# A change to a kernel

A Trainium2 kernel in raw Bass. Each change is traced through the code before it is run; then its result is given, and at the end why.

## The inputs

From the reference program:

~~~python
kernel_name = 'mk_macaron_d1_jaxref_r8_966d9e'
~~~

The reference program's inputs, by name, type and shape:

~~~text
L0_attn_hidden_states: float32 [16, 256, 128]
L0_attn_Wq: float32 [128, 128]
L0_attn_Wk: float32 [128, 128]
L0_attn_Wv: float32 [128, 128]
L0_attn_Wb: float32 [128, 4]
L0_attn_conv_q_w: float32 [128, 4]
L0_attn_conv_k_w: float32 [128, 4]
L0_attn_conv_v_w: float32 [128, 4]
L0_attn_ms_w3: float32 [128, 3]
L0_attn_ms_w15: float32 [128, 15]
L0_attn_ms_w31: float32 [128, 31]
L0_attn_kernel_mix_w: float32 [96, 32]
L0_attn_channel_mixer_w: float32 [128, 128]
L0_attn_fusion_w1: float32 [140, 256]
L0_attn_fusion_b1: float32 [256]
L0_attn_fusion_w2: float32 [256, 12]
L0_attn_fusion_b2: float32 [12]
L0_attn_o_norm_w: float32 [32]
L0_attn_Wo: float32 [128, 128]
L0_ffn_gate_w: float32 [8, 128]
L0_ffn_wi_gate: float32 [8, 512, 128]
L0_ffn_wi_up: float32 [8, 512, 128]
L0_ffn_wo: float32 [8, 128, 512]
~~~

## The kernel

This version passes the check below. Parts that the changes do not touch are left out, as marked.

~~~python
from contextlib import ExitStack
import numpy as np
import concourse.bass as bass
from concourse import mybir
F32 = mybir.dt.float32
F32R = mybir.dt.float32r
BF16 = mybir.dt.bfloat16
U32 = mybir.dt.uint32
ALU = mybir.AluOpType
ACT = mybir.ActivationFunctionType
AX = mybir.AxisListType
P = 128
BATCH, SEQ, D = 16, 256, 128
H, DH = 4, 32
CHUNK = 32
NT = BATCH * SEQ // P
TPP = 4
NPAIR = NT // TPP
# ... lines 19 to 21 left out
E, TOPK, F = 8, 2, 512
CAP = int(BATCH * SEQ / E * 1.25)
SLOTS = E * CAP
CT = CAP // P
HALF = CAP // 2
# ... lines 27 to 34 left out
GRP = 8
YB = NT
SEQS = GRP * P // SEQ
HALVES = 2
HCH = NCH // HALVES
# ... lines 40 to 43 left out
NGRP = NT // GRP
# ... lines 45 to 50 left out
C_TRASH = C_TOKEN + NT
C_END = C_TRASH + 2 * CT
ROW = D + 1 + TOPK
WIDE = ROW + D
NX = 4
OPEN_TILES = 3
SPARE = 2 * CT * P
NTOK = BATCH * SEQ
APART = 2 * NTOK
NL = SLOTS // P
S_LANE, S_BASE, S_ROW, S_TILE = 0, P, P + NL, P + NL + 1
# ... lines 62 to 68 stand in the diff
    c[:, C_ID:C_ID + P] = np.eye(P)
    c[:, C_HEAD:C_HEAD + H] = p[:, None] // DH == np.arange(H)[None, :]
    e = np.arange(CHUNK)
    c[:, C_NEG:C_NEG + CHUNK] = -1.0 * (e[None, :] < p[:, None] % CHUNK)
    c[:, C_INC:C_INC + CHUNK] = p[:, None] % CHUNK <= e[None, :]
    c[:, C_IOTA:C_IOTA + E] = np.arange(E)
    c[:, C_TOKEN:C_TOKEN + NT] = p[:, None] + P * np.arange(NT)[None, :] - APART
    c[:, C_TRASH:C_END] = NTOK + p[:, None] + P * np.arange(2 * CT)[None, :]
    return c
def spot_constants():
# ... lines 79 to 82 left out
    c[:, S_TILE:S_END] = P * np.arange(NT)
# ... lines 84 to 87 left out
def bc(ap, shape):
    return ap.to_broadcast(list(shape))
# ... lines 90 to 92 left out
    def sb(self, name, shape, dt=F32):
        return self.ctx.enter_context(self.nc.sbuf_tensor(name, list(shape), dt))
    def ps(self, name, shape, dt=F32):
        return self.ctx.enter_context(self.nc.psum_tensor(name, list(shape), dt))
    def sem(self, name):
        return self.ctx.enter_context(self.nc.semaphore(name))
class Raw:
# ... lines 100 to 132 left out
    def folding(self, pool, k, folded):
        w31 = lambda lag: self.ms31[:, LAGS - 1 - lag:LAGS - lag]
        head = lambda h: slice(h * DH, h * DH + DH)
        wide = lambda ap: bc(ap.unsqueeze(2), [P, H, DH])
# ... lines 137 to 215 left out
    def __init__(self, eng, sem, base=0):
        self.eng, self.sem, self.base, self.n = eng, sem, base, 0
# ... lines 218 to 221 left out
def scatter(pool, k, io, j, sent):
    pool.indirect_dma_start(io.queue, bass.IndirectOffsetOnAxis(ap=k.slot[:, j, 1:2], axis=0),
                            k.xn[:, j, :], None, bounds_check=SLOTS - 1, oob_is_err=False).then_inc(sent, 16)
# ... lines 225 to 227 left out
def gather(pool, table, index, dst, got):
    pool.indirect_dma_start(dst, None, table, bass.IndirectOffsetOnAxis(ap=index, axis=0)).then_inc(got, 16)
# ... lines 230 to 234 left out
def find_spots(dve, link, place, base, lane):
    link(dve.tensor_scalar(base, place, -(P - 1) / 2.0, ROUND, ALU.add, ALU.add))
    link(dve.tensor_scalar(base, base, -ROUND, None, ALU.add))
    link(dve.tensor_tensor(lane, place, base, ALU.subtract))
def mark_spots(dve, link, k, g, base, lane, by_lane, by_base, spots, marked):
    dve.tensor_tensor(by_lane, bc(k.spots[:, S_LANE:S_LANE + P].unsqueeze(1), [P, GRP, P]),
                      bc(lane.unsqueeze(2), [P, GRP, P]), ALU.is_equal)
    link(dve.tensor_tensor(by_base, bc(k.spots[:, S_BASE:S_BASE + NL].unsqueeze(1), [P, GRP, NL]),
                           bc(base.unsqueeze(2), [P, GRP, NL]), ALU.is_equal))
    dve.tensor_scalar(spots[:, :, 0, :], by_base, k.spots[:, S_ROW:S_ROW + 1], None, ALU.mult)
    dve.tensor_tensor(spots[:, :, 1, :], by_base,
                      bc(k.spots[:, S_TILE + g * GRP:S_TILE + (g + 1) * GRP].unsqueeze(2), [P, GRP, NL]),
# ... lines 247 to 255 left out
                            bounds_check=NTOK - 1, oob_is_err=False).then_inc(stored, 16)
def route(nc, io, keep, raw):
    k = keep
    with ExitStack() as ctx:
# ... lines 260 to 267 stand in the diff
        hot = sb("hot", [P, GRP, TOPK, E], BF16)
        seen = [sb(f"seen{i}", [P, 1, TOPK * E], BF16) for i in range(2)]
        more = sb("more", [P, TOPK * E])
        prod, pos = sb("prod", [P, GRP * TOPK, E]), sb("pos", [P, GRP, TOPK])
        place, valid = sb("place", [P, NT, TOPK]), sb("valid", [P, NT, TOPK])
        warm = sb("warm", [P, 2 * P], BF16)
        gap, ratio, share = sb("gap", [P, NT]), sb("ratio", [P, NT]), sb("share", [P, NT, TOPK])
# ... lines 275 to 277 left out
        tri = sb("tri", [P, 2 * P])
        ptr = m.ps("r1_ptr", [P, 2, 512])
        pidle = m.ps("r1_pidle", [P, 512])
        plog = [m.ps(f"r1_plog{i}", [P, 512]) for i in range(2)]
        ppos, plist, pbase = (m.ps("r1_" + n, [P, 512]) for n in ("ppos", "plist", "pbase"))
        chain = sem("chain")
        xgot, cleared, cgot, wiped = [sem(f"xgot{i}") for i in range(NGRP)], sem("cleared"), sem("cgot"), sem("wiped")
        sgot, later = sem("sgot"), sem("later")
        summed, centred = sem("summed"), sem("centred")
        varied, rooted, factored, normed = sem("varied"), sem("rooted"), sem("factored"), sem("normed")
# ... lines 288 to 293 stand in the diff
        block = ctx.enter_context(nc.Block(no_gpsimd_drain=True))
        @block.sync
        def _(sp):
            x = io.x.rearrange("(n p) d -> p n d", p=P)
            def keep_rows(g):
                sp.wait_ge(normed, g + 1)
                sp.dma_start(table_rows(io.table, g), k.xn[:, own(g), :]).then_inc(k.tabled, 16)
            sp.dma_start(k.x[:, own(0), :], x[:, own(0), :]).then_inc(xgot[0], 16)
            sp.dma_start(k.const[:], io.const).then_inc(cgot, 16)
            sp.dma_start(k.gate[:], io.gate).then_inc(cgot, 16)
            sp.dma_start(tri[:], io.tri).then_inc(cgot, 16)
            for g in range(1, NGRP):
                sp.dma_start(k.x[:, own(g), :], x[:, own(g), :]).then_inc(xgot[g], 16)
# ... lines 307 to 319 left out
            keep_rows(2)
            keep_rows(3)
            sp.wait_ge(later, 16 * (len(loads) + 2))
        @block.vector
# ... lines 324 to 336 stand in the diff
                dve.scalar_tensor_tensor(k.gate[:], plist[:, 0:E], -1.0 / D, k.gate[:], ALU.mult, ALU.add).then_inc(centred, 1)
# ... lines 338 to 345 stand in the diff
                for j in range(GRP):
                    last = dve.max(top[:, g * GRP + j, :], logit[:, j, :])
                link(last)
                for j in range(GRP):
                    last = dve.max_index(index[:, j, :], top[:, g * GRP + j, :], logit[:, j, :])
                last.then_inc(ranked, 1)
            def one_hot(g):
                dve.wait_ge(ranked, g + 1)
                link(dve.tensor_tensor(
                    hot[:], bc(k.const[:, C_IOTA:C_IOTA + E].unsqueeze(1).unsqueeze(1), [P, GRP, TOPK, E]),
                    bc(index[:, :, 0:TOPK].unsqueeze(3), [P, GRP, TOPK, E]), ALU.is_equal))
                dve.sem_inc(counted, 1)
            def tally(g):
                link(dve.tensor_reduce(more[:], hot[:].rearrange("p a b c -> p (b c) a"), AX.X, ALU.add))
                link(dve.tensor_tensor(k.count[:], k.count[:], more[:], ALU.add))
                dve.tensor_copy(seen[(g + 1) % 2][:, 0, :], k.count[:])
            def assign(g):
                dve.wait_ge(placed, g + 1)
                link(dve.tensor_tensor(prod[:], ppos[:, 0:GRP * TOPK * E].rearrange("p (a b) -> p a b", b=E),
                                       hot[:].rearrange("p a b c -> p (a b) c"), ALU.mult))
                link(dve.tensor_reduce(pos[:].rearrange("p a b -> p (a b)"), prod[:], AX.X, ALU.add))
                dve.tensor_scalar(valid[:, own(g), :], pos[:], float(CAP), None, ALU.is_lt)
                link(dve.scalar_tensor_tensor(place[:, own(g), :], index[:, :, 0:TOPK], float(CAP), pos[:],
                                              ALU.mult, ALU.add))
                link(dve.scalar_tensor_tensor(place[:, own(g), :], place[:, own(g), :], -float(SLOTS), valid[:, own(g), :],
                                              ALU.add, ALU.mult))
                dve.tensor_scalar(k.slot[:, own(g), :], place[:, own(g), :], float(SLOTS), None, ALU.add).then_inc(slotted, 1)
            def mark(g):
                if not g:
                    dve.wait_ge(sgot, 16)
                find_spots(dve, link, place[:, own(g), 0], base[:], lane[:])
                behind(dve, listed, g)
                mark_spots(dve, link, k, g, base[:], lane[:], by_lane[:], by_base[:], spots[:], marked)
            dve.memset(warm[:], 0.0).then_inc(warmed, 1)
            for i, eps in enumerate((LN_EPS, L2_EPS, RMS_EPS)):
                last = dve.memset(k.eps[:, i:i + 1], eps)
            last.then_inc(warmed, 1)
            dve.memset(seen[0][:], 0.0)
# ... lines 384 to 419 stand in the diff
            mark(3)
            dve.wait_ge(listed, NGRP)
            link(dve.tensor_copy(found[:], plist[:, 0:NL]))
            dve.tensor_tensor(k.inv[:], found[:], plist[:, NL:2 * NL], ALU.add).then_inc(indexed, 1)
            dve.wait_ge(based, 1)
            dve.tensor_copy(raw.base[:].rearrange("p a b -> p (a b)"), pbase[:, 0:3 * D])
            dve.wait_ge(powered, 1)
            link(dve.tensor_scalar(gap[:], ratio[:], 1.0, None, ALU.add))
            link(dve.reciprocal(share[:, :, 0], gap[:]))
            link(dve.tensor_tensor(share[:, :, 1], share[:, :, 0], ratio[:], ALU.mult))
            dve.scalar_tensor_tensor(k.share[:], share[:], 0.5, valid[:], ALU.mult, ALU.mult)
# ... lines 431 to 438 stand in the diff
                    last = act.activation(k.xn[:, j, 0:D], k.x[:, j, :], ACT.Identity, bias=offset[:, j:j + 1],
                                          scale=rstd[:, j:j + 1])
                last.then_inc(normed, 1)
            def keep(g):
                for n in range(2):
                    act.wait_ge(turned, g * 2 + n + 1)
                    act.activation(xT[:, n * 512:n * 512 + 512], ptr[:, n, :], ACT.Copy).then_inc(evac, 1)
            act.wait_ge(warmed, 2)
            act.activation(ratio[:, 0:3], k.eps[:], ACT.Sqrt)
# ... lines 448 to 461 stand in the diff
        @block.tensor
        def _(pe):
            def turn(g):
                pe.wait_ge(xgot[g], 16)
                for n in range(2):
                    behind(pe, evac, 2 * g + n - 1 if g else 0)
                    for j in range(4):
                        mm = pe.transpose(ptr[:, n, j * P:j * P + P], k.x[:, g * GRP + n * 4 + j, :],
                                          k.const[:, C_ID:C_ID + P])
                    mm.then_inc(turned, 1)
            def score(g):
                if not g:
# ... lines 474 to 482 stand in the diff
                pe.matmul(ppos[:, 0:GRP * TOPK * E], k.upper[:], flat, start=True, stop=False)
                for j in range(GRP - 1):
                    pe.matmul(ppos[:, (j + 1) * TOPK * E:GRP * TOPK * E], k.ones[:],
                              bc(flat[:, j:j + 1, :], [P, GRP - 1 - j, TOPK * E]), start=False, stop=False)
                pe.matmul(ppos[:, 0:GRP * TOPK * E], k.ones[:], bc(seen[g % 2][:], [P, GRP, TOPK * E]),
                          start=False, stop=True).then_inc(placed, 1)
            def list_spots(g):
                pe.wait_ge(marked, g + 1)
                for j in range(GRP):
                    at = g * GRP + j
                    mm = pe.matmul(plist[:, 0:2 * NL], by_lane[:, j, :], spots[:, j, :, :].rearrange("p t a -> p (t a)"),
                                   start=(at == 0), stop=(at == NT - 1))
# ... lines 495 to 499 left out
            pe.matmul(plist[:, 0:E], tri[:, P:2 * P], k.gate[:], start=True, stop=True).then_inc(summed, 1)
# ... lines 501 to 518 left out
            count(2)
            keep_clock(pe, k, pidle, 12)
            list_spots(2)
            count(3)
            keep_clock(pe, k, pidle, 10)
            list_spots(3)
            pe.wait_ge(mgot, 16 * H)
            raw.mix(pe, k, pbase).then_inc(based, 1)
            keep_clock(pe, k, pidle, 18)
        @block.gpsimd
        def _(pool):
            pool.memset(raw.blank[:], 0.0).then_inc(wiped, 1)
            pool.memset(raw.mixT[:], 0.0).then_inc(wiped, 1)
            pool.memset(raw.w1s[:], 0.0).then_inc(wiped, 1)
            pool.memset(raw.w1t[:], 0.0).then_inc(wiped, 1)
            pool.wait_ge(cleared, 16 * CLEARS)
            for j in range(EARLY):
# ... lines 536 to 561 left out
def experts(nc, io, keep, name, raw=None, spent=None):
    k = keep
    with ExitStack() as ctx:
        m = Memory(nc, ctx)
        sem = lambda s: m.sem(f"{name}_{s}")
        sb = lambda s, shape, dt=F32: m.sb(f"{name}_{s}", shape, dt)
# ... lines 568 to 570 left out
        token = sb("token", [P, TOPK * E, CT], U32)
        factor = None if raw else sb("factor", [P, TOPK * E, CT])
        xhi, xlo = ([sb(f"x{n}{i}", [P, CAP], F32R) for i in range(2)] for n in ("hi", "lo"))
        whi, wlo = ([sb(f"w{n}{i}", [P, 2, F], F32R) for i in range(2)] for n in ("hi", "lo"))
        sg = [sb(f"sg{i}", [P, HALF]) for i in range(2)]
        hid = [sb(f"hid{i}", [P, FT, CAP]) for i in range(2)]
# ... lines 577 to 582 left out
        xgot = [sem(f"xgot{i}") for i in range(NX)]
# ... lines 584 to 594 left out
        NQ = TOPK * E
# ... lines 596 to 598 left out
        TURN_AT = lambda q: 1 if q else 5
        REST_AT = 1
        SPLIT_AT = (3, 5)
        EVAC_AT = (3, 4, 5, 6, 7)
# ... lines 603 to 609 stand in the diff
        def rows_of(q):
            return xs[q % NX]
        def picked_in(buffer, end):
            return len([p for p in range(1, end) if p % NX == buffer])
# ... lines 614 to 639 left out
        def _(sp):
            def load_rows(q):
                c, e = divmod(q, E)
                if q == E:
                    sp.wait_ge(queued, 16 * NT)
                rows_read(sp, q - NX)
                if not c:
                    sp.dma_start(rows_of(q), io.line[e * CAP:(e + 1) * CAP, :].rearrange(
                        "(s p) d -> p s d", p=P)).then_inc(xgot[q % NX], 16)
                    return
                sp.dma_start(rows_of(q)[:, :, 0:ROW], io.queue[e * CAP:(e + 1) * CAP, :].rearrange(
                    "(s p) d -> p s d", p=P)).then_inc(xgot[q % NX], 16)
# ... lines 652 to 660 left out
            def store(q):
                c, e = divmod(q, E)
                sp.wait_ge(rready, CT * (q + 1))
                sp.dma_start(io.rows[e * CAP:(e + 1) * CAP, :].rearrange("(s p) d -> p s d", p=P),
# ... lines 665 to 669 left out
            else:
                sp.wait_ge(k.lined, 16 * NT)
# ... lines 672 to 697 left out
        def _(pe):
            def turn(q, part):
                if q >= LINED:
                    pe.wait_ge(xgot[q % NX], rows_got(q))
                elif q:
                    pe.wait_ge(picked[q % NX], rows_got(q))
                behind(pe, xsplit, 2 * q - 1 + part if q else 0)
# ... lines 705 to 713 left out
            def down(tile):
                q, s = divmod(tile, CT)
                par = q % 2
                if s == 0:
                    pe.wait_ge(hidden, NB * q + (NB if q < LAST else FT))
                    behind(pe, dgot[par], 16 * (q // 2))
                if q == LAST and s == 2:
                    pe.wait_ge(hidden, NB * q + NB)
                behind(pe, rready, tile - 1)
# ... lines 723 to 726 left out
            def gate_up(q, n):
                par = q % 2
                c, f = divmod(n, FT)
                behind(pe, hidden, NB * q + n - 1)
# ... lines 731 to 741 left out
            for q in range(NQ):
                pe.wait_ge(wsplit, 2 * q + 2)
                for n in range(NB):
# ... lines 745 to 754 left out
                    elif q and q < LAST and n in DOWN_AT:
                        down(CT * (q - 1) + DOWN_AT.index(n))
# ... lines 757 to 759 left out
        def _(act):
            def high_rows(q, part):
                act.wait_ge(turned, 2 * q + part + 1)
                cols = slice(FIRST_PART, CAP) if part else slice(0, FIRST_PART)
                act.activation(xhi[q % 2][:, cols], pt[:, part, 0:cols.stop - cols.start], ACT.Copy).then_inc(evac, 1)
            def high(q, i):
# ... lines 766 to 768 left out
                act.activation(whi[par][:, i, :], w[par][:, i, :], ACT.Copy).then_inc(rounded, 1)
# ... lines 770 to 772 left out
            for q in range(NQ):
                for n in range(NB):
                    act.wait_ge(gued, 2 * (q * NB + n) + 1)
                    act.activation(sg[n % 2][:], pg[n % 2][:, 0:HALF], ACT.Silu).then_inc(silued, 1)
                    if q + 1 < NQ and n in SPLIT_AT:
                        high(q + 1, SPLIT_AT.index(n))
# ... lines 779 to 784 left out
        def _(dve):
# ... lines 786 to 789 left out
            def low_rows(q, half):
                par = q % 2
                cols = slice(FIRST_PART, CAP) if half else slice(0, FIRST_PART)
                dve.wait_ge(evac, 2 * q + half + 1)
                if half and q // E in BY_TOKEN:
                    index(q)
                dve.tensor_tensor(xlo[par][:, cols], pt[:, half, 0:cols.stop - cols.start], xhi[par][:, cols],
                                  ALU.subtract).then_inc(xsplit, 1)
            def evacuate(tile):
# ... lines 799 to 806 left out
                elif q < E:
                    dve.scalar_tensor_tensor(rows[q % NR][:, s, :], down_bank(tile), factor[:, q, s:s + 1],
                                             rows_of(q)[:, s, ROW:WIDE], ALU.mult, ALU.add).then_inc(rready, 1)
                else:
                    dve.tensor_scalar(rows[q % NR][:, s, :], down_bank(tile), factor[:, q, s:s + 1], None,
                                      ALU.mult).then_inc(rready, 1)
            def index(q):
                row = rows_of(q)
                if raw:
                    dve.tensor_scalar(token[:, q, :], row[:, :, D], float(APART), None, ALU.add).then_inc(indexed, 1)
                else:
                    dve.tensor_copy(factor[:, q, :], row[:, :, D + 1 + q // E])
                    spare = C_TRASH + q % 2 * CT
                    dve.scalar_tensor_tensor(token[:, q, :], row[:, :, D], float(2 * APART),
# ... lines 821 to 824 left out
            for q in range(NQ):
                for n in range(NB):
# ... lines 827 to 833 left out
                    elif q and q < LAST and n in EVAC_AT:
                        evacuate(CT * (q - 1) + EVAC_AT.index(n))
                    if not q and n == REST_AT:
                        low_rows(0, 1)
                    if q + 1 < NQ and n in ROWS_AT(q):
                        low_rows(q + 1, ROWS_AT(q).index(n))
                    if q + 1 < NQ and n in SPLIT_AT:
                        low_weights(q + 1, SPLIT_AT.index(n))
# ... lines 842 to 844 left out
        def _(pool):
# ... lines 846 to 851 left out
            def fetch(begin, end):
                for j in range(begin, end):
                    gather(pool, io.rows, k.slot[:, j, 0:1], k.xn[:, j, 0:D], k.fetched)
# ... lines 855 to 864 left out
            if raw:
# ... lines 866 to 868 left out
                sent = EARLY
                for q in range(3, E):
# ... lines 871 to 875 left out
                    for _ in range(SENT_WITH[q]):
# ... lines 877 to 879 left out
                assert sent == NT
                for _ in folding:
                    pass
                pool.wait_ge(queued, 16 * NT)
# ... lines 884 to 889 left out
            else:
                for n in range(GRP):
                    pool.wait_ge(hidden, n + 1)
                    send(NT - GRP + n, NT - GRP + n + 1)
# ... lines 894 to 900 left out
def behind(eng, sem, value):
    if value > 0:
        eng.wait_ge(sem, value)
def substitute(eng, link, nmat, inv, prod, first, last, left=0, right=CHUNK):
    for j in range(max(first, left), last):
        own = slice(left, min(j + 1, right))
        shape = [P, CHUNK - 1 - j, own.stop - own.start]
        part = prod[:, 0:shape[1] * shape[2]].rearrange("p (i c) -> p i c", i=shape[1])
        factor = nmat[:, j, j + 1:CHUNK].unsqueeze(2)
        link(eng.tensor_tensor(part, bc(inv[:, j:j + 1, own], shape), bc(factor, shape), ALU.mult))
        rest = inv[:, j + 1:CHUNK, own]
        link(eng.tensor_tensor(rest, rest, part, ALU.add))
def attention(nc, io, keep, spent):
# ... lines 914 to 921 left out
    with ExitStack() as ctx:
        m = Memory(nc, ctx)
        sem = lambda s: m.sem("a_" + s)
        sb = lambda s, shape, dt=F32: m.sb("a_" + s, shape, dt)
        second = k.w[:].rearrange("p a b -> p (a b)")[:, 0:GRP * D].rearrange("p (j d) -> p j d", d=D)
        stat, mv = sb("stat", [P, GRP, 6]), sb("mv", [P, GRP, 2])
        std, rstd = sb("std", [P, GRP]), sb("rstd", [P, GRP])
# ... lines 929 to 958 left out
        top, oss, ors = sb("ltop", [P, HCH * H]), sb("oss", [P, HCH * H]), sb("ors", [P, HCH * H])
# ... lines 960 to 964 left out
        logit = sb("logit", [P, GRP, E])
        best, index = sb("best", [P, GRP, 8]), sb("index", [P, GRP, 8], U32)
        hot = sb("hot", [P, GRP, TOPK, E], BF16)
        seen = [sb(f"seen{i}", [P, 1, TOPK * E], BF16) for i in range(2)]
        more = sb("more", [P, TOPK * E])
        hits, pos = sb("hits", [P, GRP * TOPK, E]), sb("pos", [P, GRP, TOPK])
        place, valid = sb("place", [P, NT, TOPK]), sb("valid", [P, GRP, TOPK])
        gap, ratio, share = sb("gap", [P, GRP]), sb("ratio", [P, GRP]), sb("share", [P, GRP, TOPK])
        offset = sb("offset", [P, GRP])
# ... lines 974 to 984 left out
        combined, varied, rooted, normed = (sem(n) for n in ("combined", "varied", "rooted",
                                                                       "normed"))
        turned, xhigh, xlow = sem("turned"), sem("xhigh"), sem("xlow")
        projected, bprojected, silued, tanhed, squared, sumsq, measured = (
            sem(n) for n in ("projected", "bprojected", "silued", "tanhed", "squared", "sumsq", "measured"))
        ksquared, ksummed, krooted = (sem(n) for n in ("ksquared", "ksummed", "krooted"))
        factored, inverted = sem("factored"), sem("inverted")
# ... lines 992 to 1023 left out
        def _(sp):
# ... lines 1025 to 1030 left out
            for a in range(2, NGRP):
                own = slice(a * GRP, (a + 1) * GRP)
                sp.dma_start(k.xn[:, own, 0:D], rows[:, own, :]).then_inc(loaded[1], 16)
# ... lines 1034 to 1036 left out
            sp.dma_start(io.out[NTOK:, :].rearrange("(n p) d -> p n d", p=P), bc(k.const[:, 0:D].unsqueeze(1), [P, 2 * CT, D])).then_inc(k.written, 16)
# ... lines 1038 to 1041 left out
            for a in range(NGRP):
# ... lines 1043 to 1048 left out
                for half in range(HALVES):
                    behind(sp, zdone, 6 * a + 3 * half - 1)
# ... lines 1051 to 1061 left out
        def _(pool):
            def fetch(a, first=0, last=GRP):
                behind(pool, combined, a)
# ... lines 1065 to 1080 left out
            def invert(a):
# ... lines 1082 to 1084 left out
                pool.wait_ge(factored, a + 1)
# ... lines 1086 to 1090 left out
                for j in range(CHUNK - 1):
                    substitute(pool, steps.done, nmat, inv, prod, j, j + 1)
                    if a >= 2 and j in PUT_AT:
                        put(a - 2, PUT_AT.index(j), PUT_AT.index(j) + 1)
# ... lines 1095 to 1137 left out
            for j in range(OWN, GRP):
                rest = pool.tensor_scalar(k.xn[:, last * GRP + j, 0:D], k.x[:, last * GRP + j, :], rmv[:, j, 0:1],
# ... lines 1140 to 1146 left out
        def _(pe):
            ident = k.const[:, C_ID:C_ID + P]
            def turn(a, halves=(0, 1)):
                for b in halves:
# ... lines 1151 to 1154 left out
                    behind(pe, zkept, 6 * (a - 1) + 3 - b if a else 0)
                    for j in range(4):
                        mm = pe.transpose(pz[:, b, j * P:j * P + P], k.xn[:, a * GRP + b * 4 + j, 0:D], ident)
# ... lines 1158 to 1232 left out
            def lengths(a, b):
                pe.wait_ge(squared, 2 * a + b + 1)
                if not b:
                    behind(pe, mskept, 2 * a - 1)
# ... lines 1237 to 1243 left out
            def turn_values(g, half):
                if half:
                    pe.wait_ge(vkept, 2 * g + 1)
                else:
                    behind(pe, posread, g)
# ... lines 1249 to 1251 left out
            def gram(a, j):
                if not a:
                    pe.wait_ge(silued, 4)
                elif j == 0:
                    pe.wait_ge(silued, UNITS * a + 4)
                    behind(pe, ukept, 2 * a)
                    behind(pe, wkept, 2 * a)
# ... lines 1259 to 1269 left out
            def solve(g, half):
# ... lines 1271 to 1273 left out
                else:
# ... lines 1275 to 1277 left out
                    behind(pe, oscaled, 2 * g)
                    behind(pe, crossed, 2 * g)
# ... lines 1280 to 1309 left out
            def update(g, n):
                if n:
                    pe.wait_ge(subbed, 7 * g + n)
                else:
                    pe.wait_ge(ukept, 2 * g + 1)
                    behind(pe, okept, 2 * g)
                    behind(pe, crossed, 2 * g - 1)
# ... lines 1317 to 1343 left out
            def channels(q):
# ... lines 1345 to 1348 left out
                else:
                    behind(pe, okept, q - 1)
# ... lines 1351 to 1429 left out
            def route_count(r):
# ... lines 1431 to 1434 left out
                pe.matmul(ppos[:, 0:GRP * TOPK * E], k.upper[:], flat, start=True, stop=False)
                for j in range(GRP - 1):
                    pe.matmul(ppos[:, (j + 1) * TOPK * E:GRP * TOPK * E], k.ones[:],
                              bc(flat[:, j:j + 1, :], [P, GRP - 1 - j, TOPK * E]), start=False, stop=False)
                pe.matmul(ppos[:, 0:GRP * TOPK * E], k.ones[:], bc(seen[r % 2][:], [P, GRP, TOPK * E]),
# ... lines 1440 to 1554 left out
        def _(dve):
# ... lines 1556 to 1560 left out
            def combine(a, c):
# ... lines 1562 to 1566 left out
                for j in range(GRP):
                    row = second[:, j, :] if aside else k.xn[:, a * GRP + j, 0:D]
# ... lines 1569 to 1573 left out
            def statistics(a, mv, varied, ahead=()):
                for j in range(GRP):
                    if j not in ahead:
                        last = dve.bn_stats(stat[:, j, :], tile(a, j))
                link(last)
                for j in range(GRP):
                    last = dve.bn_aggr(mv[:, j, :], stat[:, j, :])
                last.then_inc(varied, 1)
            def normalise(a, mv, std, rstd, rooted, normed, first=0, end=GRP):
                dve.wait_ge(rooted, a + 1)
                if not first:
                    link(dve.reciprocal(rstd[:], std[:]))
                for j in range(first, end):
                    last = dve.tensor_scalar(k.xn[:, a * GRP + j, 0:D], tile(a, j), mv[:, j, 0:1], rstd[:, j:j + 1],
                                             ALU.subtract, ALU.mult)
                if end == GRP:
                    last.then_inc(normed, 1)
# ... lines 1591 to 1598 left out
            def open_statistics(b):
                own = range(b * OWN, b * OWN + OWN)
                for j in own:
                    last = dve.bn_stats(stat[:, j, :], tile(0, j))
# ... lines 1603 to 1605 left out
                last.then_inc(varied if b else half_varied, 1)
            def open_normalise(b):
                own = slice(b * OWN, b * OWN + OWN)
                dve.wait_ge(rooted if b else half_rooted, 1)
# ... lines 1610 to 1630 left out
            def cross_values(a):
# ... lines 1632 to 1635 left out
                dve.tensor_tensor(heads, heads, bc(norm[:].unsqueeze(2), [P, NH, DH]), ALU.mult).then_inc(vready, 1)
# ... lines 1637 to 1650 left out
            def mask(a, j):
# ... lines 1652 to 1656 left out
                dve.tensor_tensor(loc[a % 2][:, own, :], part(a % 2),
                                  bc(k.const[:, C_INC:C_INC + CHUNK].unsqueeze(1), lanes), ALU.mult).then_inc(masked, 1)
            def invert_first(first, last):
                dve.wait_ge(factored, 1)
                substitute(dve, link, nmat, inv, flat(u[:]), first, last, 0, SPLIT)
            def factors(a):
# ... lines 1663 to 1665 left out
                dve.transpose(both(nmat[:]), both(low[:])).then_inc(factored, 1)
# ... lines 1667 to 1747 left out
            def rescale(q):
# ... lines 1749 to 1751 left out
                dve.tensor_tensor(by_head(delta[half][:]), by_head(delta[half][:]),
                                  bc(ors[:].unsqueeze(2), [P, HCH * H, DH]), ALU.mult).then_inc(scaled, 1)
# ... lines 1754 to 1758 left out
            def pick(r):
                dve.wait_ge(scored, r + 1)
                scores = po[:, 0, 0:GRP * E] if r == NGRP - 1 else pp[:, 0, 0:GRP * E]
                dve.tensor_copy(logit[:].rearrange("p a b -> p (a b)"), scores).then_inc(read_scores, 1)
# ... lines 1763 to 1771 left out
            def one_hot(r):
                dve.wait_ge(ranked, r + 1)
                link(dve.tensor_tensor(
                    hot[:], bc(k.const[:, C_IOTA:C_IOTA + E].unsqueeze(1).unsqueeze(1), [P, GRP, TOPK, E]),
                    bc(index[:, :, 0:TOPK].unsqueeze(3), [P, GRP, TOPK, E]), ALU.is_equal))
                dve.sem_inc(counted, 1)
                if r + 1 < NGRP:
                    link(dve.tensor_reduce(more[:], hot[:].rearrange("p a b c -> p (b c) a"), AX.X, ALU.add))
                    link(dve.tensor_tensor(k.count[:], k.count[:], more[:], ALU.add))
                    link(dve.tensor_copy(seen[(r + 1) % 2][:, 0, :], k.count[:]))
            def shares(r):
# ... lines 1783 to 1787 left out
                dve.tensor_scalar(k.xn[:, own, D + 1:ROW], share[:], 0.5, None, ALU.mult).then_inc(shared, 1)
            def assign(r):
# ... lines 1790 to 1798 left out
                dve.tensor_scalar(k.slot[:, own, :], place[:, own, :], float(SLOTS), None, ALU.add).then_inc(slotted, 1)
# ... lines 1800 to 1821 left out
            def odd(g, n):
# ... lines 1823 to 1847 left out
                if ahead and not here and n == 4:
                    invert_first(0, 5)
                    dve.wait_ge(rooted, g + 3)
                    link(dve.reciprocal(rstd[:], std[:]))
                    dve.scalar_tensor_tensor(offset[:], mv[:, :, 0], -1.0, rstd[:], ALU.mult, ALU.mult).then_inc(leveled, 1)
# ... lines 1853 to 1948 left out
            dve.scalar_tensor_tensor(offset[:], rmv[:, :, 0], -1.0, rrstd[:], ALU.mult, ALU.mult).then_inc(rfactored, 1)
# ... lines 1950 to 1954 left out
        def _(act):
            def root_rows(a):
                act.wait_ge(varied, a + 1)
                act.activation(std[:], mv[:, :, 1], ACT.Sqrt, bias=k.eps[:, 0:1]).then_inc(rooted, 1)
            def open_root(b):
                own = slice(b * OWN, b * OWN + OWN)
                act.wait_ge(varied if b else half_varied, 1)
                act.activation(std[:, own], mv[:, own, 1], ACT.Sqrt,
                               bias=k.eps[:, 0:1]).then_inc(rooted if b else half_rooted, 1)
            def normalise_rows(a):
                act.wait_ge(leveled, 1)
                for j in range(GRP):
                    last = act.activation(k.xn[:, a * GRP + j, 0:D], k.x[:, a * GRP + j, :], ACT.Identity,
                                          bias=offset[:, j:j + 1], scale=rstd[:, j:j + 1])
                last.then_inc(normed, 1)
            def high_rows(a, b):
                act.wait_ge(turned, 2 * a + b + 1)
                act.activation(xhi[a % 2][:, 2 * b:2 * b + 2, PAD:PAD + SEQ],
                               pz[:, b, :].rearrange("p (s l) -> p s l", s=2), ACT.Copy).then_inc(xhigh, 1)
# ... lines 1974 to 1980 left out
            def tanh_betas(a, b):
                act.wait_ge(bprojected, 2 * a + b + 1)
                raw = low[:].rearrange("p a b -> p (a b)").rearrange("p (n s c) -> p n s c", n=NCH, s=SEQS)
                act.activation(by_seq(raw, b), bank(b), ACT.Tanh, scale=0.5).then_inc(tanhed, 1)
            def square_keys(a):
                act.wait_ge(kkept, a + 1)
                act.activation(inv[:].rearrange("p a b -> p (a b)"), kn[a % 2][:].rearrange("p n s d -> p (n s d)"),
                               ACT.Square).then_inc(ksquared, 1)
            def root_keys(a):
                act.wait_ge(ksummed, a + 1)
                act.activation(norm[:], ksum[:], ACT.Sqrt, bias=k.eps[:, 1:2]).then_inc(krooted, 1)
            def silu_queries(a, b):
# ... lines 1993 to 1997 left out
                act.activation(sq[:], part[:, :, 2 * b:2 * b + 2, :], ACT.Square).then_inc(squared, 1)
            def silu_values(a, unit):
# ... lines 2000 to 2005 left out
                act.activation(vhi[:, 2 * b:2 * b + 2, LAGS - 1:LAGS - 1 + SEQ].rearrange("p s (n c) -> p s n c", n=NCH),
                               by_seq(v32, b), ACT.Copy).then_inc(vhigh, 1)
            def keep_values(g, half):
# ... lines 2009 to 2011 left out
                act.activation(v[:, half * HCH:half * HCH + HCH, :].rearrange("p n d -> p (n d)"), pp[:, 0, :],
                               ACT.Copy).then_inc(vkept, 1)
            def measure(a):
                act.wait_ge(sumsq, 2 * a + 2)
                act.activation(root[:].rearrange("p n h -> p (n h)"), pp[:, 1, 0:NH], ACT.Sqrt,
                               bias=k.eps[:, 1:2]).then_inc(measured, 1)
# ... lines 2018 to 2049 left out
            def keep_scales(q):
                act.wait_ge(chaned, q + 1)
                behind(act, mixed, q - 2)
                act.activation(ms[q % 3][:].rearrange("p n d -> p (n d)"), pp[:, 1, :], ACT.Copy).then_inc(mskept, 1)
            def keep_means(q):
                act.wait_ge(meanturned, q + 1)
                behind(act, hidden, 2 * q)
                act.activation(meanT[:].rearrange("p n s c -> p (n s c)"), pp[0:STACK, 1, :], ACT.Copy,
                               scale=1.0 / DH).then_inc(meankept, 1)
            def gelu(q, f):
# ... lines 2060 to 2062 left out
                act.activation(hdn[:, f, :, :, :], pp[:, f, :].rearrange("p (s n c) -> p n s c", s=SEQS, n=HCH), ACT.Gelu,
                               bias=k.b1[:, f:f + 1]).then_inc(gelued, 1)
# ... lines 2065 to 2069 left out
            def square(q):
                act.wait_ge(mixed, q + 1)
                act.activation(direct[:], delta[q % 2][:], ACT.Square).then_inc(sqd, 1)
            def root_mix(q):
                act.wait_ge(summed, q + 1)
                act.activation(ors[:], oss[:], ACT.Sqrt, bias=k.eps[:, 2:3], scale=1.0 / DH).then_inc(orooted, 1)
            def keep_mixture(q):
                act.wait_ge(oturned, q + 1)
                behind(act, done, q)
                act.activation(oT[:].rearrange("p s n c -> p n s c"),
                               mixback[q % 2].rearrange("p (n s c) -> p n s c", n=HCH, s=SEQS),
                               ACT.Copy).then_inc(okept, 1)
            def route_root(r):
                act.wait_ge(rvaried, r + 1)
                act.activation(rstd1[:], rmv[:, :, 1], ACT.Sqrt, bias=k.eps[:, 0:1]).then_inc(rrooted, 1)
            def route_keep(r, half):
                act.wait_ge(rturned, 2 * r + half + 1)
                bank = pz[:, 0, :] if r == NGRP - 1 and not half else pp[:, 0, :]
                act.activation(x2T[:, half * 512:half * 512 + 512], bank, ACT.Copy).then_inc(revac, 1)
# ... lines 2089 to 2183 left out
            for j in range(OWN):
                rest = act.activation(k.xn[:, last * GRP + j, 0:D], k.x[:, last * GRP + j, :], ACT.Identity,
                                      bias=offset[:, j:j + 1], scale=rrstd[:, j:j + 1])
            rest.then_inc(rnormed, 1)
            route_power(last)
class Kept:
    def __init__(self, m):
# ... lines 2191 to 2201 left out
        self.eps = m.sb("eps", [P, 3])
# ... lines 2203 to 2207 left out
        self.xn, self.x = self.wide[:, :, 0:ROW], self.wide[:, :, ROW:WIDE]
# ... lines 2209 to 2211 left out
        self.stored = [[m.sem(f"stored{c}{i}") for i in range(4)] for c in range(TOPK)]
# ... lines 2213 to 2227 left out
        self.tri = given("tri")
# ... lines 2229 to 2288 left out
~~~

## The check

Each version is built for the chip and then run in the instruction-level simulator with its race detector on. The run must end, and the outputs must be finite and agree with the reference within bounds. A version can fail by a data race, a semaphore race, a deadlock, NaN or inf, wrong values, a read of memory that it has not written, or a refusal by the build. The simulator fills memory that was never written with NaN and refuses most reads of bytes that still belong to an earlier tile. The race detector takes semaphore waits and drains, with what follows from them, as order. Queue order serves between TensorE's matmuls and transposes, except in the row-tile case below; on another engine it does not order a compute instruction's write after an earlier compute instruction's read, whatever the distance. It also counts as data races, when nothing orders them, two engines on one PSUM bank and 32-partition quadrant, reads included; two matmuls from different row tiles of one tiling mode into one bank and quadrant; and two Pool instructions in which different Q7 cores both read or both write the same 16 partitions, the cores being counted from each operand's start partition. A wait on an engine's compute instruction covers its earlier compute instructions. Most reads of SBUF or PSUM bytes last written under another tensor's name are refused, padding included.

## Change 1, to the kernel above

~~~diff
--- before.py
+++ after.py
@@ -62,7 +62,7 @@
 S_END = S_TILE + NT
 CLEARS = 2
 ROUND = 1.5 * 2.0 ** 30
-EARLY = 22
+EARLY = 18
 def shape_constants():
     c = np.zeros((P, C_END), np.float32)
     p = np.arange(P)
@@ -260,8 +260,9 @@
         m = Memory(nc, ctx)
         sem = lambda s: m.sem("r1_" + s)
         sb = lambda s, shape, dt=F32: m.sb("r1_" + s, shape, dt)
-        stat, mv = sb("stat", [P, GRP, 6]), sb("mv", [P, NT, 2])
+        stat, mv = sb("stat", [P, GRP, 6]), sb("mv", [P, GRP, 2])
         std, rstd, offset = sb("std", [P, NT]), sb("rstd", [P, NT]), sb("offset", [P, NT])
+        level, spread = sb("level", [P, NT]), sb("spread", [P, NT])
         xT = sb("xT", [P, GRP * P])
         logit = sb("logit", [P, GRP, E])
         top, index = sb("top", [P, NT, 8]), sb("index", [P, GRP, 8], U32)
@@ -288,6 +289,7 @@
         turned, evac, scored, gapped, powered = (sem(n) for n in ("turned", "evac", "scored", "gapped", "powered"))
         ranked, counted, placed, slotted = sem("ranked"), sem("counted"), sem("placed"), sem("slotted")
         mgot, based, warmed, indexed = sem("mgot"), sem("based"), sem("warmed"), sem("indexed")
+        totalled, levelled, squared = sem("totalled"), sem("levelled"), sem("squared")
         marked, listed = sem("marked"), sem("listed")
         def own(g):
             return slice(g * GRP, (g + 1) * GRP)
@@ -324,13 +326,13 @@
         def _(dve):
             steps = Steps(dve, chain)
             link = steps.done
-            def statistics(g):
-                dve.wait_ge(xgot[g], 16)
+            def first_statistics():
+                dve.wait_ge(xgot[0], 16)
                 for j in range(GRP):
-                    last = dve.bn_stats(stat[:, j, :], k.x[:, g * GRP + j, :])
+                    last = dve.bn_stats(stat[:, j, :], k.x[:, j, :])
                 link(last)
                 for j in range(GRP):
-                    last = dve.bn_aggr(mv[:, g * GRP + j, :], stat[:, j, :])
+                    last = dve.bn_aggr(mv[:, j, :], stat[:, j, :])
                 last.then_inc(varied, 1)
             def centre():
                 dve.wait_ge(summed, 1)
@@ -338,8 +340,11 @@
             def factor(g):
                 dve.wait_ge(rooted, g + 1)
                 link(dve.reciprocal(rstd[:, own(g)], std[:, own(g)]))
-                dve.scalar_tensor_tensor(offset[:, own(g)], mv[:, own(g), 0], -1.0, rstd[:, own(g)],
-                                         ALU.mult, ALU.mult).then_inc(factored, 1)
+                if g:
+                    dve.tensor_tensor(offset[:, own(g)], level[:, own(g)], rstd[:, own(g)], ALU.mult).then_inc(factored, 1)
+                else:
+                    dve.scalar_tensor_tensor(offset[:, own(g)], mv[:, :, 0], -1.0, rstd[:, own(g)],
+                                             ALU.mult, ALU.mult).then_inc(factored, 1)
             def rank(g):
                 dve.wait_ge(scored, g + 1)
                 link(dve.tensor_copy(logit[:].rearrange("p a b -> p (a b)"), plog[g % 2][:, 0:GRP * E]))
@@ -384,36 +389,33 @@
             dve.memset(k.slot[:], 0)
             dve.memset(k.xn[:, :, D + 1:ROW], 0.0)
             link(dve.memset(k.count[:], 0.0))
-            statistics(0)
+            first_statistics()
             centre()
             dve.wait_ge(cgot, 48)
             dve.tensor_copy(k.upper[:], tri[:, 0:P])
             dve.tensor_copy(k.ones[:], tri[:, P:2 * P])
             dve.tensor_copy(k.xn[:, :, D], k.const[:, C_TOKEN:C_TOKEN + NT])
             factor(0)
-            statistics(1)
-            factor(1)
             rank(0)
             one_hot(0)
             tally(0)
-            statistics(2)
+            rank(1)
             assign(0)
-            rank(1)
-            factor(2)
-            statistics(3)
             one_hot(1)
             tally(1)
+            factor(1)
             mark(0)
-            factor(3)
             assign(1)
             rank(2)
-            mark(1)
             one_hot(2)
             tally(2)
+            factor(2)
+            mark(1)
             assign(2)
             rank(3)
+            factor(3)
+            one_hot(3)
             mark(2)
-            one_hot(3)
             link(dve.tensor_tensor(gap[:], top[:, :, 1], top[:, :, 0], ALU.subtract))
             dve.tensor_tensor(gap[:], gap[:], rstd[:], ALU.mult).then_inc(gapped, 1)
             assign(3)
@@ -431,8 +433,22 @@
         @block.scalar
         def _(act):
             def root(g):
-                act.wait_ge(varied, g + 1)
-                act.activation(std[:, own(g)], mv[:, own(g), 1], ACT.Sqrt, bias=k.eps[:, 0:1]).then_inc(rooted, 1)
+                if g:
+                    act.wait_ge(squared, g)
+                    act.activation(std[:, own(g)], spread[:, own(g)], ACT.Sqrt, bias=k.eps[:, 0:1],
+                                   scale=1.0 / D).then_inc(rooted, 1)
+                else:
+                    act.wait_ge(varied, 1)
+                    act.activation(std[:, own(g)], mv[:, :, 1], ACT.Sqrt, bias=k.eps[:, 0:1]).then_inc(rooted, 1)
+            def squares(g):
+                act.wait_ge(totalled, g)
+                act.activation(level[:, own(g)], plog[g % 2][:, GRP * E:GRP * E + GRP], ACT.Copy,
+                               scale=-1.0 / D).then_inc(levelled, 1)
+                act.wait_ge(levelled, g)
+                for j in range(g * GRP, (g + 1) * GRP):
+                    last = act.activation(k.xn[:, j, 0:D], k.x[:, j, :], ACT.Square, bias=level[:, j:j + 1],
+                                          accum_out=spread[:, j:j + 1])
+                last.then_inc(squared, 1)
             def normalise(g):
                 act.wait_ge(factored, g + 1)
                 for j in range(g * GRP, (g + 1) * GRP):
@@ -448,14 +464,17 @@
             keep(0)
             root(0)
             keep(1)
+            normalise(0)
+            squares(1)
             root(1)
-            normalise(0)
             keep(2)
+            normalise(1)
+            squares(2)
             root(2)
-            normalise(1)
             keep(3)
+            normalise(2)
+            squares(3)
             root(3)
-            normalise(2)
             normalise(3)
             act.wait_ge(gapped, 1)
             act.activation(ratio[:], gap[:], ACT.Exp).then_inc(powered, 1)
@@ -474,9 +493,15 @@
                     pe.wait_ge(centred, 1)
                 pe.wait_ge(evac, 2 * g + 2)
                 behind(pe, ranked, g - 1)
+                behind(pe, levelled, g - 2)
                 for j in range(GRP):
                     mm = pe.matmul(plog[g % 2][:, j * E:j * E + E], xT[:, j * P:j * P + P], k.gate[:], start=True, stop=True)
                 mm.then_inc(scored, 1)
+                if g:
+                    for j in range(GRP):
+                        mm = pe.matmul(plog[g % 2][:, GRP * E + j:GRP * E + j + 1], xT[:, j * P:j * P + P], tri[:, P:P + 1],
+                                       start=True, stop=True)
+                    mm.then_inc(totalled, 1)
             def count(g):
                 pe.wait_ge(counted, g + 1)
                 flat = hot[:].rearrange("p a b c -> p a (b c)")
@@ -603,7 +628,7 @@
         LAST = NQ - 1
         LINE_PARTS = 4
         LINED = E if raw else 1
-        SENT_WITH = (0, 0, 0, 0, 2, 2, 3, 3)
+        SENT_WITH = (0, 0, 0, 1, 3, 3, 3, 4)
         FETCHED_WITH = (3, 3, 3, 3, 3, 1, 0, 0)
         BY_TOKEN = (1,) if raw else (0, 1)
         PLAIN = 0
~~~

### Trace

1. Hunks in order.
   - `EARLY` goes from 22 to 18.
   - In `route`, `mv` shrinks to [P, 8, 2], and `level` and `spread` [P, 32] appear.
   - Semaphores `totalled`, `levelled` and `squared` are added.
   - DVE `statistics(g)` becomes `first_statistics()` for group 0 only.
   - `factor(g)` uses `level` for g > 0.
   - The DVE call order changes: `rank(1)`, `factor`, `mark` and `one_hot(3)` move.
   - ACT `root(g)` reads `spread` for g > 0. New `squares(g)` reads `plog[g % 2]` columns 64 to 71 and writes `level`, `k.xn` and `spread`.
   - The ACT call order changes.
   - PE `score(g)` gains a wait on `levelled` and eight matmuls into `plog[g % 2]` columns 64 to 71, counted by `totalled`.
   - `SENT_WITH` changes.

2. Constants first. NT = 16·256/128 = 32, GRP = 8, NGRP = 4, E = 8, and GRP·E = 64. The old schedule sent 22 + (2+2+3+3) = 32 tiles. The new one sends 18 + (1+3+3+3+4) = 32, and the loop `for q in range(3, E)` includes the new entry at q = 3. `assert sent == NT` holds.

3. `mv` is now one group wide. Are there readers outside group 0? `root(0)` reads `mv[:, :, 1]`, and `factor(0)` reads `mv[:, :, 0]`. Groups 1 to 3 take the `if g` branches, which do not touch `mv`. `rooted` counts root(0..3) as 1 to 4, as `factor(g)` expects with `rooted, g + 1`. This closes.

4. Operands of the totals matmul: `tri[:, P:P + 1]` is one column of the block also copied to `k.ones`, fp32 in SBUF, with `xT` as the stationary operand. The output is one fp32 column per tile, within 512. PE already reads `tri` in the `summed` matmul, and `score(0)` waits for `centred`, which follows that. The bytes are loaded. The totals give the sum over D per token, and the scale −1/D makes `level` the negative mean.

5. `squares(g)`: does Square read `level` before it lands? `act.wait_ge(levelled, g)` stands between the Copy and the Squares. Increments run 1, 2, 3 for g = 1, 2, 3, so the wait is exact. `root(g)` waits `squared, g` before reading `spread`. The Trainium skill states that ACTIVATE computes func(scale·in + bias) and can give an accumulator output, so `spread` is the sum of (x − mean)², and root's scale 1/D gives the variance. The arithmetic is right.

6. `squares(g)` uses `k.xn[:, j, 0:D]` as scratch, and `normalise(g)` later overwrites it. The order runs Square → `squared` → `root(g)` → `rooted` → `factor(g)` → `factored` → `act.wait_ge(factored, g + 1)`. The writes are ordered. `keep_rows` waits `normed, g + 1`, so it sees normalised rows only. DVE reads `level` in `factor(g)` after `rooted`, which covers it. This closes.

7. Bank use of `plog`. `score(1)` writes plog[1][:, 0:64] with eight matmuls, and the eighth carries `mm.then_inc(scored, 1)`, making scored = 2. PE then issues eight more matmuls into plog[1][:, 64:72], the last one with `totalled`. On DVE, `rank(1)` does `dve.wait_ge(scored, g + 1)`, that is scored ≥ 2, then `tensor_copy(logit, plog[1][:, 0:64])`. Is there a wait tying this copy to the totals?
   - On the PE side nothing stands between the scored matmul and the totals.
   - On the DVE side the only wait in `rank(1)` before the copy is on `scored`. Before it come `tally(0)`, `one_hot(0)` and `rank(0)`, none of which waits on `totalled`, `levelled` or `rooted` = 2.
   - `factor(1)`, which would bring that order in through `rooted`, comes after `rank(1)`, `assign(0)`, `one_hot(1)` and `tally(1)`.

   So a TensorE write and a VectorE read share one PSUM bank and all four quadrants with no order. The columns are disjoint, but the Trainium skill's PSUM page says a different address in the same bank and quadrant still collides. The check counts this as a data race.

8. The same bank has a second pair. ACT in `squares(1)` reads plog[1][:, 64:72] after `totalled` ≥ 1, while DVE's copy of plog[1][:, 0:64] waits only for `scored` ≥ 2. Neither engine waits for the other's read, and reads against reads count too. At g = 2 `rank(2)` comes after `factor(1)`, which orders it behind levelled = 1 but not behind levelled = 2. At g = 3 `rank(3)` comes after `factor(2)`, which does not cover totalled = 3. All three groups carry both pairs.

9. Reuse of `plog`: `score(3)` waits `behind(pe, levelled, 1)`, which covers ACT's read of plog[1] for g = 1, and `behind(pe, ranked, 2)`, which covers DVE's read. `score(2)` needs `ranked` ≥ 1 only, and no ACT read of plog[0] precedes it. The reuse closes.

10. DVE order and single buffers. `index` is [P, 8, 8], one group wide. The new order is `rank(0) one_hot(0) tally(0) rank(1) assign(0)`. `rank(1)` runs `dve.max_index(index[:, j, :], …)` for group 1, and `assign(0)` then reads `index[:, :, 0:TOPK]` to form expert·CAP + pos. The passing order put `assign(0)` before `rank(1)`. Group 0's places therefore combine positions from `hot` of group 0 with expert numbers of group 1. Tokens of tiles 0 to 7 go to wrong slots, and slots can collide. Is the read itself racy? The chained `link` on `prod` in `assign(0)` lies after `max_index` and covers it, so the wrong value is ordered.

11. The rest of that order: `assign(1)` precedes `rank(2)`, and `assign(2)` precedes `rank(3)`, so `index` is intact for groups 1 to 3. `hot` is rewritten by `one_hot(1)` after `assign(0)` and its `placed` wait. `one_hot(3)` follows `assign(2)`. Those close.

12. Deadlock: `rank(1)` needs scored = 2, hence evac = 4, from `keep(1)`, which ACT issues before `normalise(0)`. `ranked` ≥ 0 is no wait. `squares(1)` needs totalled = 1, which follows at once. PE's order is partly in left-out lines, but no printed wait forms a cycle.

13. Weighing: two certain faults exist. The wrong `index` in `assign(0)` would send tokens to wrong slots. The unordered accesses to plog[1] by PE, ACT and DVE come earlier, at `rank(1)`, and the detector sees them on any schedule because no wait relates them. The forecast is a data race on a PSUM bank, with wrong values behind it.

Verdict before the run: it fails with a data race (chance of passing: 2 in 100).

### Result

The version failed with a data race.

~~~text
PsumBankConflict: PSUM bank conflict (core 0): DVE READ(r1_plog1) and the earlier PE WRITE(r1_plog1) both use PSUM bank 4, partitions 0-31, and nothing orders them: the earlier instruction is PE instruction #77 and engine DVE is only synchronized with PE instructions through #69.
Prior Instruction I-557 :  PE Matmult out=[dt.float32@r1_plog1_set+71:[[512, 128], [1, 1]]] in=[dt.float32@r1_tri_set+128:[[256, 128], [1, 1]], dt.float32@r1_xT_set+896:[[1024, 128], [1, 128]]] start_tensor_calc=True stop_tensor_calc=True tile_size=(128, 128) tile_position=(0, 0)  update:S[r1_totalled]++1
Current Instruction I-169 : DVE TensorCopy wait:S[r1_scored]>=2 out=[dt.float32@r1_logit_set:[[64, 128], [1, 64]]] in=[dt.float32@r1_plog1_set:[[512, 128], [1, 64]]]  update:S[r1_chain]++1
~~~

## Trying a fix

Step 7 found it: PE #77, I-557 at `r1_plog1` column 71, is the last of eight totals after the scored matmul #69; DVE's I-169 waits only for `r1_scored` ≥ 2. Moving totals to `pbase` separates all three engines, step 8's included. Step 10's order is mended too.

~~~diff
--- before.py
+++ after.py
@@ -400,6 +400,6 @@
             one_hot(0)
             tally(0)
+            assign(0)
             rank(1)
-            assign(0)
             one_hot(1)
             tally(1)
@@ -443,5 +443,5 @@
             def squares(g):
                 act.wait_ge(totalled, g)
-                act.activation(level[:, own(g)], plog[g % 2][:, GRP * E:GRP * E + GRP], ACT.Copy,
+                act.activation(level[:, own(g)], pbase[:, 3 * D:3 * D + GRP], ACT.Copy,
                                scale=-1.0 / D).then_inc(levelled, 1)
                 act.wait_ge(levelled, g)
@@ -494,5 +494,5 @@
                 pe.wait_ge(evac, 2 * g + 2)
                 behind(pe, ranked, g - 1)
-                behind(pe, levelled, g - 2)
+                behind(pe, levelled, g - 1)
                 for j in range(GRP):
                     mm = pe.matmul(plog[g % 2][:, j * E:j * E + E], xT[:, j * P:j * P + P], k.gate[:], start=True, stop=True)
@@ -500,5 +500,5 @@
                 if g:
                     for j in range(GRP):
-                        mm = pe.matmul(plog[g % 2][:, GRP * E + j:GRP * E + j + 1], xT[:, j * P:j * P + P], tri[:, P:P + 1],
+                        mm = pe.matmul(pbase[:, 3 * D + j:3 * D + j + 1], xT[:, j * P:j * P + P], tri[:, P:P + 1],
                                        start=True, stop=True)
                     mm.then_inc(totalled, 1)
~~~

Totals now share no bank with DVE's copies. PE waits for `levelled` ≥ g − 1 before rewriting them, and `list_spots(3)` brings `factor(3)`, hence ACT's last read, before `raw.mix`. Columns 384 to 391 lie outside the base. `assign(0)` again reads group 0's `index`. The added wait is already implied by `keep(g)`. Remaining risks are left-out uses of `pbase`, the omitted PE and Pool order, and the accumulator's initial value. Chance of passing: 82 in 100.

The patched version passed the check.

The run confirms that no race, deadlock or wrong value remains in the simulator (it was not run on a chip). The patch cures the bank fault; the swap of `rank(1)` and `assign(0)` gives up one line of the new order, and no run tested it alone. "separates all three engines" and "share no bank with DVE's copies" are false: PE, ACT and later DVE share `pbase`, ordered by semaphores.

## Why change 1 failed

The check's bank rule decides it: two engines on one bank and quadrant conflict although the columns are disjoint. The Trainium skill's PSUM page gives the same rule for the silicon. Before the change, nothing followed the scored matmul into that bank until `ranked` let PE reuse it.

A chip would be harmed if the accesses overlap: that page reports `PSUM_COLLISION`, with colliding reads mostly returning wrong data.

The trace in hindsight. Step 7 decided it. Step 8 is false in part.

Step 8's "All three groups carry both pairs" is false for group 3. PE's printed calls from `count(2)` to the end contain no `score`, so `score(3)` and its totals come before `count(2)`; DVE's `assign(2)` waits for that count's `placed` before `rank(3)`, which orders the copy after those totals. For group 2, `assign(1)`'s `placed` wait could cover the totals too, depending on where PE's left-out lines place `score(2)` against `count(1)`. No run reported the ACT read against the DVE read. Step 12 also leans on left-out PE order; the patched version ran to its end, but with `assign(0)` back before `rank(1)`, so it does not settle that step for the failing order.

The second fault, step 10's, follows from the printed order. The first run stopped at the race before any values were compared, and the patched version passes with the two calls swapped back, so no run showed the wrong values themselves.

To carry over. When extra matmuls are put into spare columns of a PSUM bank after the increment that releases its reader, order each reader against every other engine's access to the same bank and quadrant, before or after it and reads included, whatever the columns.
